# A change to a kernel

A Trainium2 kernel in raw Bass. Each change is traced through the code before it is run; then its result is given, and at the end why.

## The inputs

From the reference program:

~~~python
kernel_name = 'mk_seq_postln_d1_jaxref_r8_218c4b'
~~~

The reference program's inputs, by name, type and shape:

~~~text
L0_attn_x: float32 [16, 256, 128]
L0_attn_ln0_w: float32 [128]
L0_attn_ln0_b: float32 [128]
L0_attn_ln1_w: float32 [128]
L0_attn_ln1_b: float32 [128]
L0_attn_ln2_w: float32 [128]
L0_attn_ln2_b: float32 [128]
L0_attn_time_decay: float32 [128]
L0_attn_time_first: float32 [128]
L0_attn_tmk: float32 [128]
L0_attn_tmv: float32 [128]
L0_attn_tmr: float32 [128]
L0_attn_Wk: float32 [128, 128]
L0_attn_Wv: float32 [128, 128]
L0_attn_Wr: float32 [128, 128]
L0_attn_Wo: float32 [128, 128]
L0_attn_cmk: float32 [128]
L0_attn_cmr: float32 [128]
L0_attn_Wfk: float32 [512, 128]
L0_attn_Wfr: float32 [128, 128]
L0_attn_Wfv: float32 [128, 512]
L0_ffn_Ws1: float32 [128, 512]
L0_ffn_bs1: float32 [512]
L0_ffn_Ws2: float32 [256, 128]
L0_ffn_bs2: float32 [128]
L0_ffn_We1: float32 [12, 128, 768]
L0_ffn_be1: float32 [12, 768]
L0_ffn_We2: float32 [12, 384, 128]
L0_ffn_be2: float32 [12, 128]
L0_ffn_Wr: float32 [128, 12]
L0_ffn_br: float32 [12]
~~~

## The kernel

This version passes the check below. Parts that the changes do not touch are left out, as marked.

~~~python
import concourse.bass as bass
from concourse import mybir
from contextlib import ExitStack
def build(nc, x, out, vecs, rows, sqw, wfk, wfv, wrt, ws1, ws2, we1, we2, be1, be2, bs2):
    F32, BF16 = mybir.dt.float32, mybir.dt.bfloat16
    I32, U32 = mybir.dt.int32, mybir.dt.uint32
    ALU = mybir.AluOpType
    ACT = mybir.ActivationFunctionType
    AX = mybir.AxisListType
    ds = bass.ds
    B, T, C = x.shape
    P = 128
    N = B * T
    NT = N // P
    CT = 4
    CH = NT // CT
    W = CT * P
    SQ = W // T
    E = we1.shape[0]
    HR = we2.shape[1]
    HK = HR // P
    H1 = 2 * HR
    HF = wfk.shape[1] // P
# ... lines 24 to 30 left out
    EPS, NEG, TAU = 1e-5, -1e38, 1.5
# ... lines 32 to 41 left out
    with ctx:
        def sb(name, shape, dt=F32):
            return ctx.enter_context(nc.sbuf_tensor(name, shape, dt))
# ... lines 45 to 54 left out
        sq_sb = sb("sq_sb", [P, 5, C])
# ... lines 56 to 58 left out
        wfv_sb = sb("wfv_sb", [P, HF, C])
# ... lines 60 to 64 left out
        LN1W, LN1B, LN2W, LN2B, DECAY, FIRST, TMK, TMV, TMR, CMK, CMR, BS1 = range(12)
        NB = (E * C + C) // P
        braw = sb("braw", [P, NB])
        bleft = sb("bleft", [P, NB])
        bleft2 = sb("bleft2", [P, NB])
        bpart = [sb(f"bpart{n}", [P, NB], BF16) for n in range(3)]
        B2 = E * C // P
        be1_sb = sb("be1_sb", [E, H1])
        ones_row = sb("ones_row", [1, E])
        of_expert = sb("of_expert", [E, TILES])
        tile_bias = sb("tile_bias", [P, H1 // P, TILES])
# ... lines 76 to 82 stand in the diff
        ones_bf = sb("ones_bf", [P, P], BF16)
        upper = sb("upper", [P, P], BF16)
        lane_i = sb("lane_i", [P, P], I32)
        lane_bf = sb("lane_bf", [P, P], BF16)
        lane_f = sb("lane_f", [P, P])
        part_i = sb("part_i", [P, 1], I32)
        part_f = sb("part_f", [P, 1])
        left_i = sb("left_i", [P, NJ], I32)
# ... lines 91 to 96 left out
        half = sb("half", [P, CT])
        eps4 = sb("eps4", [P, CT])
        minus4 = sb("minus4", [P, CT])
        wait_here = sb("wait_here", [1, 1])
        lg = sb("lg", [P, NT, E])
        block_buffers = ExitStack()
        def tmp(name, shape, dt=F32):
            return block_buffers.enter_context(nc.sbuf_tensor(name, shape, dt))
# ... lines 105 to 111 stand in the diff
        z0w = tmp("z0w", [P, CT, C])
# ... lines 113 to 129 stand in the diff
        x1c = tmp("x1c", [P, CT, C])
        z2 = tmp("z2", [P, CT, C])
        h2T = tmp("h2T", [P, SQ, T + 1])
        d2 = tmp("d2", [P, SQ, T])
        xk2 = tmp("xk2", [P, W])
        kf = tmp("kf", [P, HF, W])
        th2 = tmp("th2", [P, W])
        x2c = tmp("x2c", [P, W])
        s13 = tmp("s13", [P, CT, C])
        x3c = tmp("x3c", [P, CT, C])
        xnc = tmp("xnc", [P, CT, C])
        xnTc = tmp("xnTc", [P, W])
# ... lines 142 to 180 left out
        gsh = sb("gsh", [P, HS, W])
        ash = sb("ash", [P, HS, W])
# ... lines 183 to 193 left out
        before = scratch("before", [1, TILES, E])
# ... lines 195 to 204 left out
        fst = [sb(f"fst{m}", [P, CT, 6]) for m in range(2)]
        fmv = [sb(f"fmv{m}", [P, CT, 2]) for m in range(2)]
        fve = [sb(f"fve{m}", [P, CT]) for m in range(2)]
        fne = [sb(f"fne{m}", [P, CT]) for m in range(2)]
        frs = [sb(f"frs{m}", [P, CT]) for m in range(2)]
        fnm = [sb(f"fnm{m}", [P, CT]) for m in range(2)]
        banks = [ctx.enter_context(nc.psum_tensor(f"bank{i}", [P, 512], F32)) for i in range(8)]
        pk, pv, pr, pT, pf0, pf1, pkv, po = banks
# ... lines 213 to 221 stand in the diff
            s[n] = sem(n)
        first_block = ExitStack()
        block = first_block.enter_context(nc.Block())
        @block.sync
        def _(sp):
            sp.dma_start(x_all[:, 0:CT, :], x_v[:, 0:CT, :]).then_inc(s["x_loaded"], 16)
            sp.dma_start(rows_sb[:, :], rows.partition_broadcast(P)).then_inc(s["w_loaded"], 16)
            sp.dma_start(v_sb[:, :], vecs).then_inc(s["w_loaded"], 16)
            sp.dma_start(sq_sb[:, :, :], sqw.rearrange("s p c -> p s c")).then_inc(s["w_loaded"], 16)
            sp.dma_start(wfk_sb[:, :], wfk).then_inc(s["w_loaded"], 16)
            sp.dma_start(wfv_sb[:, :, :], wfv.rearrange("(j p) c -> p j c", p=P)).then_inc(s["w_loaded"], 16)
            sp.dma_start(wrt_sb[:, :], wrt).then_inc(s["w_loaded"], 16)
            with sp.Fori(1, CH) as c:
# ... lines 235 to 243 left out
            with sp.Fori(0, CH) as c:
                sp.wait_ge(s["xn_ready"], c + 1)
                sp.dma_start(table_v[:, ds(c * CT, CT), :], xnc[:, :, :]).then_inc(s["table_written"], 16)
                sp.wait_ge(s["xnT_ready"], c + 1)
                sp.dma_start(xnT_all[:, ds(c * W, W)], xnTc[:, :]).then_inc(s["xnT_kept"], 16)
        DEPTH = 4
        def pipeline(eng, turn):
            def run(i):
                def at(lag, step, *args):
                    if not isinstance(i, int) or 0 <= i - lag < CH:
                        step(i - lag, *args)
                turn(i, at)
            for i in range(DEPTH):
                run(i)
            with eng.Fori(DEPTH, CH) as i:
# ... lines 259 to 264 stand in the diff
        @block.vector
        def _(v):
            nv = nc.vector
# ... lines 268 to 274 stand in the diff
            nv.memset(ones_row[:, :], 1.0)
            nv.memset(minus4[:, :], -1.0)
            nv.memset(half[:, :], -0.5).then_inc(s["edges"], 1)
            def prepare():
                v.wait_ge(s["w_loaded"], 6 * 16)
                nv.tensor_scalar(dec[:, 1:2], col(CMR), -1.0, 1.0, ALU.mult, ALU.add)
                nv.tensor_scalar(dec[:, 2:5], v_sb[:, TMK:TMR + 1], -1.0, 1.0, ALU.mult, ALU.add).then_inc(s["scaled"], 1)
                v.wait_ge(s["scaled"], 1)
                for n in range(3):
                    nv.tensor_scalar(mixa[:, n, :], sq_sb[:, n, :], col(TMK + n), None, ALU.mult)
# ... lines 285 to 292 stand in the diff
                v.wait_ge(s["iotas"], 1)
                nv.tensor_copy(lane_bf[:, :], lane_i[:, :])
                nv.tensor_copy(lane_f[:, :], lane_i[:, :])
                nv.tensor_copy(part_f[:, :], part_i[:, :])
                nv.tensor_copy(left_bf[:, :], left_i[:, :])
                nv.tensor_copy(thr_f[:, :], thr_i[:, :])
                nv.tensor_copy(keep_first[:, :], keep_i[:, :]).then_inc(s["scaled"], 1)
            def split_biases():
                v.wait_ge(s["expert_w_loaded"], 7 * 16)
                for n, (of, to) in enumerate(((braw, bleft), (bleft, bleft2))):
                    nv.tensor_copy(bpart[n][:, :], of[:, :]).then_inc(s["split"], 1)
                    v.wait_ge(s["split"], 2 * n + 1)
                    nv.tensor_tensor(to[:, :], of[:, :], bpart[n][:, :], ALU.subtract).then_inc(s["split"], 1)
                    v.wait_ge(s["split"], 2 * n + 2)
                nv.tensor_copy(bpart[2][:, :], bleft2[:, :]).then_inc(s["split"], 1)
            def stats(n, tiles, c):
                bn = s["bn" + n]
                for t in range(CT):
                    last = nv.bn_stats(bst[n][:, t, :], tiles[:, t, :])
                last.then_inc(bn, 1)
                v.wait_ge(bn, c * 2 + 1)
                nv.memset(wait_here[:, :], 0.0)
                for t in range(CT):
                    last = nv.bn_aggr(mv[n][:, t, :], bst[n][:, t, :])
                last.then_inc(bn, 1)
            def stats0(c):
                after(v, "nmr0", c)
                v.wait_ge(s["x_loaded"], (c + 1) * 16)
                stats("0", x_all[:, ds(c * CT, CT), :], c)
            def stats1(c):
                after(v, "nmr1", c)
                v.wait_ge(s["x0_ready"], c + 1)
                stats("1", x0_all[:, ds(c * CT, CT), :], c)
            def stats2(c):
                after(v, "nmr2", c)
                v.wait_ge(s["x1_ready"], c + 1)
                stats("2", x1c, c)
            def stats3(c):
# ... lines 331 to 336 stand in the diff
                after(v, "delta_ready", c)
                v.wait_ge(s["k_ready"], c + 1)
                for q in range(SQ):
                    last = nv.tensor_tensor_scan(pp[:, q, 1:T + 1], dec[:, 0:1].to_broadcast([P, T]),
# ... lines 341 to 424 stand in the diff
        def _(a):
            na = nc.scalar
            a.wait_ge(s["w_loaded"], 6 * 16)
            na.activation(dec[:, 5:6], col(DECAY), ACT.Exp).then_inc(s["consts"], 1)
            def apply(n, to, of):
                for t in range(CT):
                    last = na.activation(to[:, t, :], of[:, t, :], ACT.Identity,
                                         bias=nmr[n][:, t:t + 1], scale=rstd[n][:, t:t + 1])
                return last
            def norm0(c):
                a.wait_ge(s["nmr0"], c + 1)
                after(a, "z0w_ready", c)
                apply("0", z0, x_all[:, ds(c * CT, CT), :]).then_inc(s["z0_ready"], 1)
            def norm1(c):
                a.wait_ge(s["nmr1"], c + 1)
                after(a, "hT_psum", c)
                apply("1", z1, x0_all[:, ds(c * CT, CT), :]).then_inc(s["z1_ready"], 1)
            def norm2(c):
                a.wait_ge(s["nmr2"], c + 1)
                after(a, "h2_psum", c)
                apply("2", z2, x1c).then_inc(s["z2_ready"], 1)
            def norm3(c):
                a.wait_ge(s["nmr3"], c + 1)
                after(a, "xnT_psum", c)
                after(a, "table_written", c * 16)
                apply("3", xnc, x3c).then_inc(s["xn_ready"], 1)
            def affine1(c):
                a.wait_ge(s["hT_psum"], c + 1)
                after(a, "r_ready", c)
                na.activation(hT[:, :, 1:T + 1], pT[:, :].rearrange("p (q t) -> p q t", t=T), ACT.Identity,
                              bias=col(LN1B), scale=col(LN1W)).then_inc(s["hT_ready"], 1)
            def affine2(c):
                a.wait_ge(s["h2_psum"], c + 1)
                after(a, "mixed2", c)
                after(a, "r2_ready", c)
                na.activation(h2T[:, :, 1:T + 1], pT[:, :].rearrange("p (q t) -> p q t", t=T), ACT.Identity,
                              bias=col(LN2B), scale=col(LN2W)).then_inc(s["h2_ready"], 1)
            def by_channel(c):
                a.wait_ge(s["xnT_psum"], c + 1)
# ... lines 464 to 479 stand in the diff
                a.wait_ge(s["po_ready"], c + 1)
                na.activation(x1c[:, :, :], po[:, :].rearrange("p (n c) -> p n c", c=C), ACT.Copy).then_inc(s["x1_ready"], 1)
            def gate(c):
                a.wait_ge(s["r_ready"], c + 1)
                after(a, "y_half", c)
                na.activation(th[:, :], pr[:, :], ACT.Tanh, scale=0.5).then_inc(s["th_ready"], 1)
            def gate2(c):
                a.wait_ge(s["r2_ready"], c + 1)
                after(a, "x2_step", c)
                na.activation(th2[:, :], pr[:, :], ACT.Tanh, scale=0.5).then_inc(s["th2_ready"], 1)
            def relu(c, j):
                a.wait_ge(s["fk_ready"], c * HF + j + 1)
                if j < 2:
                    after(a, "kv_ready", c)
                na.activation(kf[:, j, :], pf[j % 2][:, :], ACT.Relu).then_inc(s["relu_done"], 1)
            def square(c, j):
# ... lines 496 to 516 stand in the diff
            pipeline(a, turn)
        def over_deviation(g, ve, nm, rs, nmr_, mv_, step, c, ready):
            ng = nc.gpsimd
            ng.tensor_tensor(ve[:, :], mv_[:, :, 1], eps4[:, :], ALU.add)
            ng.tensor_tensor(nm[:, :], mv_[:, :, 0], minus4[:, :], ALU.mult).then_inc(step, 1)
            g.wait_ge(step, c * 2 + 1)
            ng.tensor_tensor(rs[:, :], ve[:, :], half[:, :], ALU.pow).then_inc(step, 1)
            g.wait_ge(step, c * 2 + 2)
            ng.tensor_tensor(nmr_[:, :], nm[:, :], rs[:, :], ALU.mult).then_inc(ready, 1)
        @block.gpsimd
        def _(g):
            ng = nc.gpsimd
            ng.memset(ident[:, :], 0.0).then_inc(s["pool_consts"], 1)
            g.wait_ge(s["pool_consts"], 1)
            ng.affine_select(out=ident[:, :], in_=ident[:, :], compare_op=ALU.not_equal, fill=1.0,
                             base=0, pattern=[[-1, P]], channel_multiplier=1).then_inc(s["pool_consts"], 1)
            g.wait_ge(s["edges"], 1)
            ng.affine_select(out=upper[:, :], in_=ones_bf[:, :], compare_op=ALU.is_gt, fill=0.0,
                             base=0, pattern=[[1, P]], channel_multiplier=-1)
            ng.iota(lane_i[:, :], pattern=[[1, P]], base=0, channel_multiplier=0)
            ng.iota(part_i[:, :], pattern=[[1, 1]], base=0, channel_multiplier=1)
            ng.iota(left_i[:, :], pattern=[[-1, NJ]], base=NJ, channel_multiplier=0)
# ... lines 539 to 547 stand in the diff
                g.wait_ge(s["z0_ready"], c + 1)
                after(g, "x0_ready", c)
                ng.tensor_tensor(z0w[:, :, :], z0[:, :, :], ln0w.unsqueeze(1).to_broadcast([P, CT, C]),
                                 ALU.mult).then_inc(s["z0w_ready"], 1)
            def shift0(c):
                g.wait_ge(s["z0w_ready"], c + 1)
                ng.tensor_tensor(x0_all[:, ds(c * CT, CT), :], z0w[:, :, :],
                                 ln0b.unsqueeze(1).to_broadcast([P, CT, C]), ALU.add).then_inc(s["x0_ready"], 1)
            def change(c):
                g.wait_ge(s["h2_ready"], c + 1)
                after(g, "mixed2", c)
# ... lines 559 to 566 stand in the diff
            def residual(c):
                g.wait_ge(s["x1_ready"], c + 1)
# ... lines 569 to 583 stand in the diff
        @block.tensor
        def _(t):
            nt = nc.tensor
            t.wait_ge(s["w_loaded"], 6 * 16)
            t.wait_ge(s["mix_w_ready"], 1)
            t.wait_ge(s["pool_consts"], 2)
            t.wait_ge(s["edges"], 1)
            def turned(of):
                for n in range(CT):
                    last = nt.transpose(pT[:, n * P:(n + 1) * P], of[:, n, :], ident[:, :])
                return last
            def bank_free(i, *uses):
                for name, chunks in uses[:1] if not isinstance(i, int) else uses:
                    after(t, name, min(chunks, CH) if isinstance(i, int) else chunks)
            def mixed(c, n, to, name):
                o = to[:, :].rearrange("p (q t) -> p q t", t=T)
                nt.matmul(o, mixa[:, n, :], hT[:, :, 1:T + 1], start=True, stop=False)
                nt.matmul(o, mixb[:, n, :], hT[:, :, 0:T], start=False, stop=True).then_inc(s[name], 1)
            def keys(c):
                t.wait_ge(s["hT_ready"], c + 1)
                after(t, "delta_ready", c)
                mixed(c, 0, pk, "k_ready")
            def values(c):
                t.wait_ge(s["hT_ready"], c + 1)
                after(t, "ev_ready", c)
                mixed(c, 1, pv, "v_ready")
# ... lines 610 to 613 left out
            def turn1(c, i):
                t.wait_ge(s["z1_ready"], c + 1)
                bank_free(i, *turn1_bank(i))
                turned(z1).then_inc(s["hT_psum"], 1)
            def turn2(c, i):
                t.wait_ge(s["z2_ready"], c + 1)
                bank_free(i, *turn2_bank(i))
                turned(z2).then_inc(s["h2_psum"], 1)
            def turn3(c, i):
                t.wait_ge(s["xn_ready"], c + 1)
# ... lines 624 to 638 left out
            def receptance2(c, i):
                t.wait_ge(s["h2_ready"], c + 1)
                bank_free(i, *receptance2_bank(i))
                for n in range(CT):
                    q, at = n * P // T, n * P % T
# ... lines 644 to 646 left out
            def mixed_channels(c):
                t.wait_ge(s["sq_act"], (c + 1) * (HF // 2))
                t.wait_ge(s["sq_pool"], (c + 1) * (HF // 2))
                after(t, "x2_step", c)
                for n in range(CT):
                    for j in range(HF):
                        last = nt.matmul(pkv[:, n * P:(n + 1) * P], kf[:, j, n * P:(n + 1) * P], wfv_sb[:, j, :],
                                         start=j == 0, stop=j == HF - 1)
                last.then_inc(s["kv_ready"], 1)
            def rwkv(c):
                t.wait_ge(s["yT_ready"], c + 1)
                t.wait_ge(s["x0_ready"], c + 1)
                after(t, "x1_ready", c)
                for n in range(CT):
                    to = po[:, n * P:(n + 1) * P]
                    nt.matmul(to, ident[:, :], x0_all[:, ds(c * CT + n, 1), :].rearrange("p a c -> p (a c)"), start=True, stop=False)
                    last = nt.matmul(to, yT[:, n * P:(n + 1) * P], sq_sb[:, 3, :], start=False, stop=True)
                last.then_inc(s["po_ready"], 1)
            def receptance_bank(i):
                return ("th2_ready", i - 1), ("th_ready", i)
            def receptance2_bank(i):
                return ("th_ready", i), ("th2_ready", i - 2)
# ... lines 669 to 713 left out
        def _(sp):
            sp.wait_ge(s["table_written"], CH * 16)
            sp.wait_ge(s["xnT_kept"], CH * 16)
# ... lines 717 to 739 left out
            with sp.Fori(1, CH // YB) as r:
# ... lines 741 to 743 left out
            with sp.Fori(0, CH // 2) as r:
# ... lines 745 to 747 left out
            for b in range(2):
                sp.wait_ge(stored[b], CH // 2 * 16)
# ... lines 750 to 754 left out
        def after2(eng, name, count):
            if not (isinstance(count, int) and count <= 0):
                eng.wait_ge(name if not isinstance(name, str) else s2[name], count)
        def last_stage(eng, step):
            def steps(r):
                for m in range(YB):
                    step(r * YB + m, m, m % 2, r * (YB // 2) + m // 2, r)
            steps(0)
            if CH // YB > 2:
                with eng.Fori(1, CH // YB - 1) as r:
                    steps(r)
            steps(CH // YB - 1)
        def chunk_ahead(c, m, r):
            return None if isinstance(c, int) and c == CH - 1 else (c + 1, (m + 1) % YB, r + (m + 1) // YB)
        def later(c):
            return not (isinstance(c, int) and c == 0)
        @experts.gpsimd
        def _(g):
            ng = nc.gpsimd
            ng.memset(bias_rows[:, BS2:BS2 + C], 0.0).then_inc(s2["rows_zero"], 1)
            ng.memset(bias_rows[:, 0:BS2], 0.0).then_inc(s2["rows_zero"], 1)
            def gather(n):
# ... lines 777 to 780 left out
                ng.indirect_dma_start(xg[n % UX][:, :], None, table,
                                      bass.IndirectOffsetOnAxis(ap=row_in[:, n:n + 1], axis=0)).then_inc(gathered[n % UX], 16)
            def scatter(n):
                g.wait_ge(s2["yo_ready"], n + 1)
                ng.indirect_dma_start(routed, bass.IndirectOffsetOnAxis(ap=row_out[:, n:n + 1], axis=0), yo[n % U][:, :],
                                      None).then_inc(scattered[n % U], 16)
            def shared_act(c):
                for j in range(HS):
                    g.wait_ge(s2["sh_gelu"], c * HS + j + 1)
                    g.wait_ge(s2["sh_raw"], c * HS + j + 1)
                    ng.tensor_tensor(ash[:, j, :], ash[:, j, :], gsh[:, j, :], ALU.mult).then_inc(s2["sh_act"], 1)
            def shared_add(c):
                g.wait_ge(s2["sh_taken"], c + 1)
                ng.tensor_tensor(x_all[:, ds(c * CT, CT), :], x_all[:, ds(c * CT, CT), :],
                                 xn_all[:, ds(c * CT, CT), :], ALU.add).then_inc(s2["sh_added"], 1)
            shared_act(0)
            g.wait_ge(s2["xn_loaded"], 16)
            with g.Fori(1, CH - 2) as c:
                shared_act(c)
                shared_add(c - 1)
            for c in range(CH - 2, CH):
                shared_act(c)
                shared_add(c - 1)
            shared_add(CH - 1)
# ... lines 805 to 810 left out
            def deviation(c, b):
                g.wait_ge(s2["fin_ready"], c * 2 + 2)
                after2(g, "fin_out", c - 1)
                over_deviation(g, fve[b], fne[b], frs[b], fnm[b], fmv[b], s2["fin_pow"], c, s2["fin_nmr"])
            def add_first(c):
                at = ds(c * CT, CT)
                g.wait_ge(s2["first_weighed"], c + 1)
                ng.tensor_tensor(x_all[:, at, :], x_all[:, at, :], y_first[:, at, :], ALU.add).then_inc(s2["first_added"], 1)
            def step(c, m, b, uses, r):
                if later(c):
                    deviation(c - 1, 1 - b)
                if chunk_ahead(c, m, r):
                    add_first(c + 1)
            add_first(0)
            last_stage(g, step)
            deviation(CH - 1, 1)
        @experts.vector
        def _(v):
# ... lines 829 to 834 left out
            def over(ap, n):
                return ap.unsqueeze(2).to_broadcast([P, ap.shape[1], n])
            def under(ap, n):
                return ap.unsqueeze(1).to_broadcast([P, n, ap.shape[1]])
            for k, of in enumerate((lg, lg2)):
                routed_by(nv.tensor_reduce(top[k][:, :], of[:, :, :], AX.X, ALU.max))
                routed_by(nv.tensor_tensor(eq[:, :, :], of[:, :, :], over(top[k][:, :], E), ALU.is_equal))
                routed_by(nv.tensor_tensor(eq[:, :, :], eq[:, :, :], under(keep_first[:, :], NT), ALU.mult))
                routed_by(nv.tensor_reduce(which[:, :], eq[:, :, :], AX.X, ALU.max))
                routed_by(nv.tensor_tensor(pick[k][:, :, :], under(keep_first[:, :], NT), over(which[:, :], E), ALU.is_equal))
                if k == 0:
                    routed_by(nv.scalar_tensor_tensor(lg2[:, :, :], pick[0][:, :, :], -1e30, lg[:, :, :], ALU.mult, ALU.add))
            nv.tensor_tensor(fall[:, :], top[1][:, :], top[0][:, :], ALU.subtract).then_inc(s2["gap_ready"], 1)
            routed_by(nv.tensor_tensor(sel[:, :, :], pick[0][:, :, :], pick[1][:, :, :], ALU.add))
            v.wait_ge(s2["totals_ready"], 1)
            routed_by(nv.tensor_copy(tot[:, :, :], ps_tot[:, 0:NT * E].rearrange("p (n e) -> p e n", e=E)))
            routed_by(nv.tensor_tensor_scan(incl[:, :, :].rearrange("p e n -> p (e n)"),
                                            scan_on[:, :, :].rearrange("p e n -> p (e n)"),
                                            tot[:, :, :].rearrange("p e n -> p (e n)"), 0.0, ALU.mult, ALU.add))
            routed_by(nv.tensor_tensor(more[:, :, :], over(incl[:, :, NT - 1], NT), under(thr_f[:, :], E), ALU.is_gt))
            routed_by(nv.tensor_reduce(ntl[:, :], more[:, :, :], AX.X, ALU.add))
            routed_by(nv.tensor_tensor_scan(cumt[:, :], scan_on[:, 0, 1:E + 1], ntl[:, :], 0.0, ALU.mult, ALU.add))
            routed_by(nv.tensor_tensor(start[:, :], cumt[:, :], ntl[:, :], ALU.subtract))
            routed_by(nv.tensor_scalar(start[:, :], start[:, :], float(P), None, ALU.mult))
            routed_by(nv.tensor_tensor(more[:, :, :], incl[:, :, :], tot[:, :, :], ALU.subtract))
            routed_by(nv.tensor_tensor(more[:, :, :], more[:, :, :], over(start[:, :], NT), ALU.add))
            v.wait_ge(s2["prefix_ready"], 1)
            routed_by(nv.tensor_tensor(sc_pos[:, :, :], ps_pre[:, 0:NT * E].rearrange("p (n e) -> p n e", e=E),
                                       more[:, :, :].rearrange("p e n -> p n e"), ALU.add))
            for k in range(K):
                routed_by(nv.tensor_tensor(eq[:, :, :], pick[k][:, :, :], sc_pos[:, :, :], ALU.mult))
                routed_by(nv.tensor_reduce(slot[:, k, :], eq[:, :, :], AX.X, ALU.add))
# ... lines 867 to 871 left out
            routed_by(nv.tensor_tensor(before[:, :, :], cumt[0:1, :].unsqueeze(1).to_broadcast([1, TILES, E]),
                                       lane_f[0:1, 0:TILES].unsqueeze(2).to_broadcast([1, TILES, E]), ALU.is_le))
            routed_by(nv.tensor_reduce(owner_f[:, :], before[:, :, :], AX.X, ALU.add))
# ... lines 875 to 881 left out
            for lo, hi, at in ((0, U, 0), (U, SPAN, U)):
                routed_by(nv.tensor_tensor(owner_at[:, :, lo:hi], owner[:, at:at + TILES].rearrange("o (g m) -> o g m", m=U)[:, :, 0:hi - lo],
                                           places[:, lo:hi].unsqueeze(1).to_broadcast([1, GROUPS, hi - lo]), ALU.mult))
            for n, (lo, hi) in enumerate(((0, LOW), (LOW, SPAN))):
                routed_by(nv.tensor_reduce(part_of[n][:, :], owner_at[:, :, lo:hi], AX.X, ALU.add))
# ... lines 887 to 890 left out
            routed_by(nv.tensor_scalar(pad_f[:, :], lane_f[:, 0:TILES], float(P), part_f[:, 0:1], ALU.mult, ALU.add))
            nv.tensor_scalar(of_expert[:, :], ps_tot[0:E, 0:TILES], part_f[0:E, 0:1], None,
                             ALU.is_equal).then_inc(s2["of_expert_ready"], 1)
            def map_batch(q, b):
                after2(v, "map_used", q - 1)
                nv.tensor_tensor(oh_lane[b][:, :, :], lane_j[:, ds(q * JB, JB)].unsqueeze(2).to_broadcast([P, JB, P]),
                                 lane_bf[:, :].unsqueeze(1).to_broadcast([P, JB, P]), ALU.is_equal)
                nv.tensor_tensor(oh_tile[b][:, :, :], tile_j[:, ds(q * JB, JB)].unsqueeze(2).to_broadcast([P, JB, TILES]),
                                 lane_bf[:, 0:TILES].unsqueeze(1).to_broadcast([P, JB, TILES]),
                                 ALU.is_equal).then_inc(s2["tiles_step"], 1)
                v.wait_ge(s2["tiles_step"], q + 1)
                nv.tensor_scalar(tile_val[b][:, :, 0, :], oh_tile[b][:, :, :], part_f[:, 0:1], None, ALU.mult)
                nv.tensor_tensor(tile_val[b][:, :, 1, :], oh_tile[b][:, :, :],
                                 left_bf[:, ds(q * JB, JB)].unsqueeze(2).to_broadcast([P, JB, TILES]),
                                 ALU.mult).then_inc(s2["tiles_ready"], 1)
# ... lines 906 to 912 left out
            nv.tensor_scalar(row_f[:, :], ps_map[:, TILES:2 * TILES], -float(P), float(SLOTS), ALU.mult, ALU.add)
            nv.scalar_tensor_tensor(row_pad[:, :], ps_map[:, TILES:2 * TILES], 0.0, pad_f[:, :], ALU.is_equal,
                                    ALU.mult).then_inc(s2["rows_step"], 1)
            v.wait_ge(s2["rows_step"], 1)
            nv.tensor_tensor(row_g[:, :], row_f[:, :], row_pad[:, :], ALU.add).then_inc(s2["rows_step"], 1)
            v.wait_ge(s2["rows_step"], 2)
            nv.tensor_tensor(row_out[:, :], row_g[:, :], ps_map[:, 0:TILES], ALU.add).then_inc(s2["rows_step"], 1)
            v.wait_ge(s2["rows_step"], 3)
            nv.tensor_scalar(row_in[:, :], row_out[:, :], N - 1, None, ALU.bitwise_and).then_inc(s2["rows_ready"], 1)
            def act_of(n):
                for j in range(HK):
                    at = slice(j * P, (j + 1) * P)
# ... lines 925 to 927 left out
                    nv.scalar_tensor_tensor(actT[n % UA][:, at], ps_a[j][:, 0:P], tile_bias[:, j, n:n + 1], gl[n % 2][:, at],
                                            ALU.add, ALU.mult).then_inc(s2["act_ready"], 1)
# ... lines 930 to 940 left out
            routed_by(nv.tensor_scalar(total[:, :], rel[:, :], 1.0, None, ALU.add))
            routed_by(nv.reciprocal(wt[0][:, :], total[:, :]))
            nv.tensor_tensor(wt[1][:, :], rel[:, :], wt[0][:, :], ALU.mult).then_inc(s2["weights_ready"], 1)
            v.wait_ge(s2["weights_ready"], 1)
            def step(c, m, b, uses, r):
                v.wait_ge(y_loaded[m], (r + 1) * 32)
                v.wait_ge(s2["first_added"], c + 1)
                after2(v, "fin_out", c - 1)
                for t in range(CT):
                    last = nv.scalar_tensor_tensor(fin[b][:, t, :], y_second[:, ds(c * CT + t, 1), :].rearrange("p a c -> p (a c)"),
                                                   wt[1][:, ds(c * CT + t, 1)],
                                                   x_all[:, ds(c * CT + t, 1), :].rearrange("p a c -> p (a c)"), ALU.mult, ALU.add)
                last.then_inc(s2["fin_sum"], 1)
                v.wait_ge(s2["fin_sum"], c + 1)
                for t in range(CT):
                    last = nv.bn_stats(fst[b][:, t, :], fin[b][:, t, :])
                last.then_inc(s2["fin_ready"], 1)
                v.wait_ge(s2["fin_ready"], c * 2 + 1)
                nv.memset(wait_here[:, :], 0.0)
                for t in range(CT):
                    last = nv.bn_aggr(fmv[b][:, t, :], fst[b][:, t, :])
                last.then_inc(s2["fin_ready"], 1)
            last_stage(v, step)
        @experts.scalar
        def _(a):
            na = nc.scalar
            def shared(c):
                for j in range(HS):
                    a.wait_ge(s2["sh_gate"], c * HS + j + 1)
                    after2(a, "sh_act", (c - 1) * HS + j + 1)
                    na.activation(gsh[:, j, :], sh_ps[HS + j][:, :], ACT.Gelu, bias=col(BS1 + HS + j)).then_inc(s2["sh_gelu"], 1)
                for j in range(HS):
# ... lines 973 to 975 left out
                    na.activation(ash[:, j, :], sh_ps[j][:, :], ACT.Identity, bias=col(BS1 + j)).then_inc(s2["sh_raw"], 1)
            def shared_take(c):
                a.wait_ge(s2["sh_out"], c + 1)
                na.activation(x_all[:, ds(c * CT, CT), :], sh_y[:, :].rearrange("p (n c) -> p n c", c=C),
                              ACT.Copy).then_inc(s2["sh_taken"], 1)
            shared(0)
            with a.Fori(1, CH) as c:
                shared(c)
                shared_take(c - 1)
            shared_take(CH - 1)
            a.wait_ge(s2["bias_psum"], 1)
            na.activation(tile_bias[:, :, :].rearrange("p j n -> p (j n)"), ps_pre[:, 0:H1 // P * TILES],
                          ACT.Copy).then_inc(s2["bias_ready"], 1)
            a.wait_ge(s2["bias_ready"], 1)
            def take_x(n):
                a.wait_ge(s2["xT_psum"], n + 1)
                after2(a, "up_ready", (n - U + 1) * HK)
                na.activation(xT[n % U][:, :], ps_x[:, 0:P], ACT.Copy).then_inc(s2["xT_ready"], 1)
            def gelu_of(n):
                for j in range(HK):
                    a.wait_ge(s2["gate_ready"], n * HK + j + 1)
                    after2(a, "act_ready", (n - 2) * HK + j + 1)
                    na.activation(gl[n % 2][:, j * P:(j + 1) * P], ps_g[j][:, 0:P], ACT.Gelu,
                                  bias=tile_bias[:, HK + j, n:n + 1]).then_inc(s2["gelu_ready"], 1)
# ... lines 1000 to 1006 left out
            na.activation(rel[:, :], fall[:, :], ACT.Exp, scale=1.0 / TAU).then_inc(s2["fall_exp"], 1)
            def normed(c, b, uses):
                a.wait_ge(s2["fin_nmr"], c + 1)
                after2(a, stored[b], uses * 16)
                for t in range(CT):
                    last = na.activation(fo[b][:, t, :], fin[b][:, t, :], ACT.Identity,
                                         bias=fnm[b][:, t:t + 1], scale=frs[b][:, t:t + 1])
                last.then_inc(s2["fin_out"], 1)
            def weigh(c, m, r):
                a.wait_ge(y_loaded[m], (r + 1) * 32)
                for t in range(CT):
                    row = y_first[:, ds(c * CT + t, 1), :].rearrange("p a c -> p (a c)")
                    last = na.activation(row, row, ACT.Copy, scale=wt[0][:, ds(c * CT + t, 1)])
                last.then_inc(s2["first_weighed"], 1)
            def step(c, m, b, uses, r):
                ahead = chunk_ahead(c, m, r)
                if ahead:
                    weigh(*ahead)
                if later(c):
                    normed(c - 1, 1 - b, uses - (1 - b))
            a.wait_ge(s2["weights_ready"], 1)
            weigh(0, 0, 0)
            last_stage(a, step)
            normed(CH - 1, 1, CH // 2 - 1)
        @experts.tensor
        def _(t):
            nt = nc.tensor
            t.wait_ge(s["expert_w_loaded"], 7 * 16)
            t.wait_ge(s["xnT_kept"], CH * 16)
# ... lines 1036 to 1043 left out
            def shared_in(c, parts=(GATE, UP)):
                for half_, name, free in parts:
                    for j in range(HS):
                        after2(t, free, c * HS - HS + j + 1)
                        nt.matmul(sh_ps[half_ + j][:, :], ws1_sb[:, (half_ + j) * P:(half_ + j + 1) * P],
                                  xnT_all[:, ds(c * W, W)], start=True, stop=True).then_inc(s2[name], 1)
# ... lines 1050 to 1058 left out
            def map_batch(q, b):
                t.wait_ge(s2["tiles_ready"], q + 1)
                for j in range(JB):
                    last = nt.matmul(ps_map[:, 0:2 * TILES], oh_lane[b][:, j, :],
                                     tile_val[b][:, j, :, :].rearrange("p a n -> p (a n)"),
                                     start=isinstance(q, int) and q == 0 and j == 0,
                                     stop=isinstance(q, int) and q == NQ - 1 and j == JB - 1)
# ... lines 1066 to 1101 left out
            LEAD = CH - 2
# ... lines 1103 to 1117 left out
            shared_in(CH - 1)
            shared_out(CH - 2)
            bias_of_tiles()
            pair(0)
            shared_out(CH - 1)
# ... lines 1123 to 1127 left out
            t.wait_ge(s2["sh_gelu"], CH * HS)
            t.wait_ge(s2["sh_raw"], CH * HS)
# ... lines 1130 to 1132 left out
            def group(r):
                for m in range(UX):
# ... lines 1135 to 1139 left out
                    if isinstance(n, int) and n == 0:
                        t.wait_ge(s2["sh_taken"], CH)
                    if not (isinstance(n, int) and n + 2 >= TILES):
                        turn_x((m + 2) % UX, n + 2, r + (m + 2) // UX)
                    if not (isinstance(n, int) and n == 0):
# ... lines 1145 to 1151 left out
def kernel(**inputs):
# ... lines 1153 to 1159 left out
    arrays = {
# ... lines 1161 to 1163 left out
        "sqw": np.stack([a[f"attn_{n}"].T for n in ("Wk", "Wv", "Wr", "Wo", "Wfr")]),
        "wfk": a["attn_Wfk"].T,
        "wfv": a["attn_Wfv"].T,
# ... lines 1167 to 1181 left out
~~~

## The check

Each version is built for the chip and then run in the instruction-level simulator with its race detector on. The run must end, and the outputs must be finite and agree with the reference within bounds. A version can fail by a data race, a semaphore race, a deadlock, NaN or inf, wrong values, a read of memory that it has not written, or a refusal by the build. The simulator fills memory that was never written with NaN and refuses most reads of bytes that still belong to an earlier tile.

## Change 1, to the kernel above

~~~diff
--- before.py
+++ after.py
@@ -76,7 +76,7 @@
         rows_sb = sb("rows_sb", [P, 2 * C + E])
         ln0w, ln0b, br_sb = rows_sb[:, 0:C], rows_sb[:, C:2 * C], rows_sb[:, 2 * C:2 * C + E]
         mix2 = sb("mix2", [P, 2, C])
-        dec = sb("dec", [P, 6])
+        dec = sb("dec", [P, 7])
         def col(n):
             return v_sb[:, n:n + 1]
         ident = sb("ident", [P, P])
@@ -105,7 +105,6 @@
         bst = {n: tmp(f"bst{n}", [P, CT, 6]) for n in "0123"}
         mv = {n: tmp(f"mv{n}", [P, CT, 2]) for n in "0123"}
         veps = {n: tmp(f"veps{n}", [P, CT]) for n in "0123"}
-        negm = {n: tmp(f"negm{n}", [P, CT]) for n in "0123"}
         rstd = {n: tmp(f"rstd{n}", [P, CT]) for n in "0123"}
         nmr = {n: tmp(f"nmr{n}", [P, CT]) for n in "0123"}
         z0 = tmp("z0", [P, CT, C])
@@ -113,17 +112,13 @@
         z1 = tmp("z1", [P, CT, C])
         hT = tmp("hT", [P, SQ, T + 1])
         pp = tmp("pp", [P, SQ, T + 1])
-        ab = tmp("ab", [P, 2, SQ, T + 1])
-        gap = tmp("gap", [P, 2, W])
-        below_p = tmp("below_p", [P, 2, W])
-        below_m = tmp("below_m", [P, 2, W])
-        e_plus = tmp("e_plus", [P, 2, W])
-        e_minus = tmp("e_minus", [P, 2, W])
-        old_in_state, new_in_output = e_plus[:, 0, :], e_plus[:, 1, :]
-        new_in_state, old_in_output = e_minus[:, 0, :], e_minus[:, 1, :]
-        e2v = tmp("e2v", [P, W])
-        new_v = tmp("new_v", [P, W])
-        nd = tmp("nd", [P, 2, W])
+        ba = tmp("ba", [P, 2, W + 1])
+        gap = tmp("gap", [P, W])
+        clipped = tmp("clipped", [P, 4, W])
+        ex = tmp("ex", [P, 6, W])
+        old_in_output, old_in_state, new_in_state, new_in_output = (ex[:, n, :] for n in range(4))
+        dn = tmp("dn", [P, 2, W])
+        gated = tmp("gated", [P, W])
         th = tmp("th", [P, W])
         rec = tmp("rec", [P, W])
         yT = tmp("yT", [P, W])
@@ -213,9 +208,9 @@
         pf = (pf0, pf1)
         s = {}
         for n in ("w_loaded mix_w_ready x_loaded consts pool_consts edges scaled "
-                  "bn0 bn1 bn2 bn3 pow0 pow1 pow2 pow3 nmr0 nmr1 nmr2 nmr3 "
+                  "bn0 bn1 bn2 bn3 var0 var1 var2 var3 pow0 pow1 pow2 pow3 nmr0 nmr1 nmr2 nmr3 "
                   "z0_ready z0w_ready x0_ready z1_ready hT_psum hT_ready k_ready v_ready r_ready "
-                  "pp_ready delta_ready gaps_ready exp_ready ev_ready states_ready rec_ready s13_ready y_half nd_ready den_ready th_ready yT_ready "
+                  "pp_ready delta_ready clipped exp_ready ev_ready states_ready rec_ready s13_ready y_half nd_ready den_ready th_ready yT_ready "
                   "po_ready x1_ready z2_ready h2_psum h2_ready d2_ready mixed2 fk_ready relu_done split "
                   "sq_pool sq_act r2_ready th2_ready kv_ready x2_step x3_ready xn_ready xnT_psum xnT_ready "
                   "logits_psum logits_ready table_written xnT_kept expert_w_loaded iotas").split():
@@ -259,6 +254,9 @@
                 run(i)
             for i in range(CH, CH + DEPTH):
                 run(i)
+        def first_norm(i, k, step, *args):
+            if isinstance(i, int) and 2 * i + k < CH:
+                step(2 * i + k, *args)
         def after(eng, name, count):
             if not (isinstance(count, int) and count <= 0):
                 eng.wait_ge(s[name], count)
@@ -268,7 +266,7 @@
             nv.memset(hT[:, :, 0:1], 0.0)
             nv.memset(h2T[:, :, 0:1], 0.0)
             nv.memset(pp[:, :, 0:1], NEG)
-            nv.memset(ab[:, :, :, 0:1], 0.0)
+            nv.memset(ba[:, :, 0:1], 0.0)
             nv.memset(ones_bf[:, :], 1.0)
             nv.memset(scan_on[:, :, :], 1.0)
             nv.memset(eps4[:, :], EPS)
@@ -285,8 +283,11 @@
                     last = nv.tensor_scalar(mixb[:, n, :], sq_sb[:, n, :], dec[:, 2 + n:3 + n], None, ALU.mult)
                 nv.tensor_scalar(mix2[:, 0, :], sq_sb[:, 4, :], col(CMR), None, ALU.mult)
                 last = nv.tensor_scalar(mix2[:, 1, :], sq_sb[:, 4, :], dec[:, 1:2], None, ALU.mult)
+                nv.tensor_scalar(sq_sb[:, 3, :], sq_sb[:, 3, :], 0.5, None, ALU.mult)
+                last = nv.tensor_scalar(wfv_sb[:, :, :], wfv_sb[:, :, :], 0.5, None, ALU.mult)
                 last.then_inc(s["mix_w_ready"], 1)
                 v.wait_ge(s["consts"], 1)
+                nv.tensor_scalar(dec[:, 6:7], col(FIRST), -1.0, None, ALU.mult)
                 nv.tensor_scalar(dec[:, 0:1], dec[:, 5:6], -1.0, None, ALU.mult).then_inc(s["scaled"], 1)
                 v.wait_ge(s["scaled"], 2)
                 nv.memset(scan_on[:, :, 0:1], 0.0)
@@ -331,6 +332,15 @@
                 after(v, "nmr3", c)
                 v.wait_ge(s["x3_ready"], c + 1)
                 stats("3", x3c, c)
+            def guarded(c, n):
+                after(v, "nmr" + n, c)
+                v.wait_ge(s["bn" + n], c * 2 + 2)
+                nv.tensor_scalar(veps[n][:, :], mv[n][:, :, 1], EPS, None, ALU.add).then_inc(s["var" + n], 1)
+            def shift_of(c, n):
+                v.wait_ge(s["pow" + n], c + 1)
+                after(v, ("z0_ready", "z1_ready", "z2_ready", "xn_ready")[int(n)], c)
+                nv.scalar_tensor_tensor(nmr[n][:, :], mv[n][:, :, 0], -1.0, rstd[n][:, :], ALU.mult,
+                                        ALU.mult).then_inc(s["nmr" + n], 1)
             def by_sequence(ap):
                 return ap.rearrange("p (q t) -> p q t", t=T)
             def maximum(c):
@@ -341,84 +351,88 @@
                                                  pk[:, q * T:(q + 1) * T], NEG, ALU.add, ALU.max)
                 last.then_inc(s["pp_ready"], 1)
             def gaps(c):
-                after(v, "gaps_ready", c)
+                after(v, "clipped", c)
                 v.wait_ge(s["pp_ready"], c + 1)
-                nv.scalar_tensor_tensor(by_sequence(gap[:, 0, :]), pp[:, :, 0:T], dec[:, 0:1], by_sequence(pk[:, :]),
-                                        ALU.add, ALU.subtract)
-                nv.scalar_tensor_tensor(by_sequence(gap[:, 1, :]), by_sequence(pk[:, :]), col(FIRST), pp[:, :, 0:T],
-                                        ALU.add, ALU.subtract).then_inc(s["delta_ready"], 1)
+                nv.tensor_tensor(by_sequence(gap[:, :]), by_sequence(pk[:, :]), pp[:, :, 0:T],
+                                 ALU.subtract).then_inc(s["delta_ready"], 1)
+            def clip(c):
+                after(v, "exp_ready", c)
+                v.wait_ge(s["delta_ready"], c + 1)
+                for n, (edge, op) in enumerate(((dec[:, 6:7], ALU.max), (dec[:, 0:1], ALU.max),
+                                                (dec[:, 0:1], ALU.min), (dec[:, 6:7], ALU.min))):
+                    last = nv.tensor_scalar(clipped[:, n, :], gap[:, :], edge, None, op)
+                last.then_inc(s["clipped"], 1)
             def weigh_v(c):
                 after(v, "states_ready", c)
                 after(v, "den_ready", c)
                 v.wait_ge(s["exp_ready"], c + 1)
                 v.wait_ge(s["v_ready"], c + 1)
-                nv.tensor_tensor(e2v[:, :], new_in_state, pv[:, :], ALU.mult)
-                nv.tensor_tensor(new_v[:, :], new_in_output, pv[:, :], ALU.mult).then_inc(s["ev_ready"], 1)
+                nv.tensor_tensor(ex[:, 4:6, :], ex[:, 2:4, :], pv[:, :].unsqueeze(1).to_broadcast([P, 2, W]),
+                                 ALU.mult).then_inc(s["ev_ready"], 1)
             def states(c):
                 after(v, "nd_ready", c)
                 v.wait_ge(s["ev_ready"], c + 1)
-                for q in range(SQ):
-                    at = slice(q * T, (q + 1) * T)
-                    nv.tensor_tensor_scan(ab[:, 0, q, 1:T + 1], old_in_state[:, at], e2v[:, at], 0.0, ALU.mult, ALU.add)
-                    last = nv.tensor_tensor_scan(ab[:, 1, q, 1:T + 1], old_in_state[:, at], new_in_state[:, at], 0.0,
-                                                 ALU.mult, ALU.add)
-                last.then_inc(s["states_ready"], 1)
+                nv.tensor_tensor_scan(ba[:, 0, 1:W + 1], old_in_state, new_in_state, 0.0, ALU.mult, ALU.add)
+                nv.tensor_tensor_scan(ba[:, 1, 1:W + 1], old_in_state, ex[:, 4, :], 0.0,
+                                      ALU.mult, ALU.add).then_inc(s["states_ready"], 1)
             def carried(c):
                 after(v, "yT_ready", c)
                 v.wait_ge(s["states_ready"], c + 1)
-                for n in range(2):
-                    last = nv.tensor_tensor(by_sequence(nd[:, n, :]), ab[:, n, :, 0:T], by_sequence(old_in_output), ALU.mult)
-                last.then_inc(s["nd_ready"], 1)
+                nv.tensor_tensor(dn[:, :, :], old_in_output.unsqueeze(1).to_broadcast([P, 2, W]), ba[:, :, 0:W],
+                                 ALU.mult).then_inc(s["nd_ready"], 1)
             def one_over(c):
                 after(v, "yT_ready", c)
                 v.wait_ge(s["den_ready"], c + 1)
-                nv.reciprocal(rec[:, :], nd[:, 1, :]).then_inc(s["rec_ready"], 1)
+                nv.reciprocal(rec[:, :], dn[:, 0, :]).then_inc(s["rec_ready"], 1)
             def output(c):
                 v.wait_ge(s["den_ready"], c + 1)
                 v.wait_ge(s["th_ready"], c + 1)
-                after(v, "po_ready", c)
-                nv.scalar_tensor_tensor(yT[:, :], th[:, :], 1.0, nd[:, 0, :], ALU.add, ALU.mult).then_inc(s["y_half"], 1)
-                v.wait_ge(s["y_half"], c + 1)
-                v.wait_ge(s["rec_ready"], c + 1)
-                nv.scalar_tensor_tensor(yT[:, :], yT[:, :], 0.5, rec[:, :], ALU.mult, ALU.mult).then_inc(s["yT_ready"], 1)
+                after(v, "yT_ready", c)
+                nv.scalar_tensor_tensor(gated[:, :], th[:, :], 1.0, dn[:, 1, :], ALU.add, ALU.mult).then_inc(s["y_half"], 1)
             def mix(c):
                 v.wait_ge(s["d2_ready"], c + 1)
                 after(v, "fk_ready", c * HF)
                 nv.scalar_tensor_tensor(by_sequence(xk2[:, :]), d2[:, :, :], col(CMK), h2T[:, :, 0:T],
                                         ALU.mult, ALU.add).then_inc(s["mixed2"], 1)
-            def x3(c):
+            def x2(c):
                 v.wait_ge(s["th2_ready"], c + 1)
                 v.wait_ge(s["kv_ready"], c + 1)
                 after(v, "x3_ready", c)
                 nv.scalar_tensor_tensor(x2c[:, :], th2[:, :], 1.0, pkv[:, :], ALU.add, ALU.mult).then_inc(s["x2_step"], 1)
-                v.wait_ge(s["x2_step"], c + 1)
-                v.wait_ge(s["s13_ready"], c + 1)
-                after(v, "xn_ready", c)
-                nv.scalar_tensor_tensor(x3c[:, :, :].rearrange("p n c -> p (n c)"), x2c[:, :], 0.5,
-                                        s13[:, :, :].rearrange("p n c -> p (n c)"),
-                                        ALU.mult, ALU.add).then_inc(s["x3_ready"], 1)
             def logits(c):
                 v.wait_ge(s["logits_psum"], c + 1)
                 nv.tensor_tensor(lg[:, ds(c * CT, CT), :], pT[:, 0:CT * E].rearrange("p (n e) -> p n e", e=E),
                                  br_sb.unsqueeze(1).to_broadcast([P, CT, E]), ALU.add).then_inc(s["logits_ready"], 1)
             def turn(i, at):
-                at(0, stats0)
+                at(1, shift_of, "1")
+                first_norm(i, 0, stats0)
+                at(4, x2)
+                at(3, stats2)
+                first_norm(i, 0, guarded, "0")
                 if isinstance(i, int) and i == 0:
                     prepare()
                 if isinstance(i, int) and i == 2:
                     split_biases()
-                at(3, stats2)
+                at(3, guarded, "2")
                 at(2, weigh_v)
-                at(4, x3)
+                first_norm(i, 0, shift_of, "0")
+                at(3, shift_of, "2")
+                first_norm(i, 1, stats0)
+                at(2, states)
                 at(4, stats3)
-                at(2, states)
+                first_norm(i, 1, guarded, "0")
                 at(2, carried)
+                at(4, guarded, "3")
                 at(1, maximum)
+                at(4, shift_of, "3")
                 at(3, mix)
                 at(1, gaps)
+                first_norm(i, 1, shift_of, "0")
                 at(2, one_over)
+                at(1, clip)
                 at(2, output)
                 at(0, stats1)
+                at(0, guarded, "1")
                 at(4, logits)
             pipeline(v, turn)
         @block.scalar
@@ -464,16 +478,13 @@
                 after(a, "logits_psum", c)
                 after(a, "xnT_kept", c * 16)
                 na.activation(xnTc[:, :], pT[:, :], ACT.Copy).then_inc(s["xnT_ready"], 1)
-            def below(c):
-                a.wait_ge(s["delta_ready"], c + 1)
-                after(a, "exp_ready", c)
-                na.activation(below_p[:, :, :], gap[:, :, :], ACT.Relu, scale=-1.0)
-                na.activation(below_m[:, :, :], gap[:, :, :], ACT.Relu).then_inc(s["gaps_ready"], 1)
             def factors(c):
-                a.wait_ge(s["gaps_ready"], c + 1)
+                a.wait_ge(s["clipped"], c + 1)
                 after(a, "den_ready", c)
-                na.activation(e_plus[:, :, :], below_p[:, :, :], ACT.Exp, scale=-1.0)
-                na.activation(e_minus[:, :, :], below_m[:, :, :], ACT.Exp, scale=-1.0).then_inc(s["exp_ready"], 1)
+                for n, (scale, shift) in enumerate(((-1.0, dec[:, 6:7]), (-1.0, dec[:, 0:1]), (1.0, dec[:, 5:6]),
+                                                    (1.0, col(FIRST)))):
+                    last = na.activation(ex[:, n, :], clipped[:, n, :], ACT.Exp, bias=shift, scale=scale)
+                last.then_inc(s["exp_ready"], 1)
             def x1(c):
                 after(a, "s13_ready", c)
                 after(a, "z2_ready", c)
@@ -496,21 +507,21 @@
                 a.wait_ge(s["relu_done"], c * HF + j + 1)
                 na.activation(kf[:, j, :], kf[:, j, :], ACT.Square).then_inc(s["sq_act"], 1)
             def turn(i, at):
+                at(2, factors)
                 at(4, relu, 1)
-                at(2, below)
                 at(4, square, 1)
                 at(4, relu, 2)
                 at(4, relu, 3)
                 at(4, square, 3)
-                at(2, factors)
                 at(3, x1)
+                first_norm(i, 0, norm0)
                 at(1, norm1)
                 at(1, affine1)
                 at(3, norm2)
+                first_norm(i, 1, norm0)
                 at(3, affine2)
                 at(2, gate)
                 at(4, norm3)
-                at(0, norm0)
                 at(3, gate2)
                 at(4, by_channel)
                 at(3, relu, 0)
@@ -539,9 +550,9 @@
             ng.iota(thr_i[:, :], pattern=[[P, NT]], base=0, channel_multiplier=0)
             ng.iota(keep_i[:, :], pattern=[[-1, E]], base=E, channel_multiplier=0).then_inc(s["iotas"], 1)
             def deviation(c, n):
-                g.wait_ge(s["bn" + n], c * 2 + 2)
+                g.wait_ge(s["var" + n], c + 1)
                 after(g, ("z0_ready", "z1_ready", "z2_ready", "xn_ready")[int(n)], c)
-                over_deviation(g, veps[n], negm[n], rstd[n], nmr[n], mv[n], s["pow" + n], c, s["nmr" + n])
+                ng.tensor_tensor(rstd[n][:, :], veps[n][:, :], half[:, :], ALU.pow).then_inc(s["pow" + n], 1)
             def weigh0(c):
                 if isinstance(c, int) and c == 0:
                     g.wait_ge(s["w_loaded"], 6 * 16)
@@ -559,8 +570,18 @@
                 ng.tensor_tensor(d2[:, :, :], h2T[:, :, 1:T + 1], h2T[:, :, 0:T], ALU.subtract).then_inc(s["d2_ready"], 1)
             def add_new(c):
                 g.wait_ge(s["nd_ready"], c + 1)
-                ng.tensor_tensor(nd[:, 0, :], nd[:, 0, :], new_v[:, :], ALU.add)
-                ng.tensor_tensor(nd[:, 1, :], nd[:, 1, :], new_in_output, ALU.add).then_inc(s["den_ready"], 1)
+                ng.tensor_tensor(dn[:, :, :], dn[:, :, :], ex[:, 3:6:2, :], ALU.add).then_inc(s["den_ready"], 1)
+            def quotient(c):
+                g.wait_ge(s["rec_ready"], c + 1)
+                g.wait_ge(s["y_half"], c + 1)
+                after(g, "po_ready", c)
+                ng.tensor_tensor(yT[:, :], gated[:, :], rec[:, :], ALU.mult).then_inc(s["yT_ready"], 1)
+            def x3(c):
+                g.wait_ge(s["x2_step"], c + 1)
+                g.wait_ge(s["s13_ready"], c + 1)
+                after(g, "xn_ready", c)
+                ng.tensor_tensor(x3c[:, :, :].rearrange("p n c -> p (n c)"), x2c[:, :],
+                                 s13[:, :, :].rearrange("p n c -> p (n c)"), ALU.add).then_inc(s["x3_ready"], 1)
             def square(c, j):
                 g.wait_ge(s["relu_done"], c * HF + j + 1)
                 ng.tensor_tensor(kf[:, j, :], kf[:, j, :], kf[:, j, :], ALU.mult).then_inc(s["sq_pool"], 1)
@@ -569,15 +590,20 @@
                 after(g, "x3_ready", c)
                 ng.tensor_tensor(s13[:, :, :], x1c[:, :, :], x_all[:, ds(c * CT, CT), :], ALU.add).then_inc(s["s13_ready"], 1)
             def turn(i, at):
-                at(0, deviation, "0")
-                at(4, deviation, "3")
+                first_norm(i, 0, deviation, "0")
+                at(4, x3)
                 at(3, change)
                 at(2, add_new)
-                at(0, weigh0)
-                at(0, shift0)
+                first_norm(i, 0, weigh0)
+                first_norm(i, 0, shift0)
+                first_norm(i, 1, deviation, "0")
+                at(4, deviation, "3")
                 at(3, residual)
                 at(3, square, 0)
                 at(3, square, 2)
+                at(2, quotient)
+                first_norm(i, 1, weigh0)
+                first_norm(i, 1, shift0)
                 at(0, deviation, "1")
                 at(2, deviation, "2")
             pipeline(g, turn)
~~~

### Trace

1. The diff, in its order.
- `dec` grows to 7 columns and `negm` goes.
- `ab`, `below_*`, `e_*`, `e2v`, `new_v`, `nd` give way to `ba`, `clipped`, `ex`, `dn`, `gated`.
- `var0..3` are added, and `gaps_ready` becomes `clipped`.
- `first_norm` runs chunks 2i and 2i+1 at integer turns.
- `prepare` halves `sq_sb[:,3]` and `wfv_sb`, and writes `dec[:,6]`.
- `guarded` and `shift_of` move to Vector, leaving only the `pow` on GpSimd.
- `gaps`, `clip`, `weigh_v`, `states`, `carried`, `output`, `x2` and Vector's turn are rewritten.
- Scalar's `factors` and turn change.
- GpSimd gains `quotient` and `x3`, with a new turn order.

2. Space. With W = 512, old: ab 2W, gap 2W, below 4W, e 4W, e2v and new_v 2W, nd 2W = 16W. New: ba 2W, gap W, clipped 4W, ex 6W, dn 2W, gated W = 16W. The extra columns fall from 2·SQ to 2. `negm` leaves 64 bytes and `dec` adds 4. There is no net growth.

3. Are the four exponentials the same? Let g = k − pp, w = dec0, u = FIRST.
- n=0: exp(−max(g,−u) − u) = exp(−relu(g+u)), old in output.
- n=1: exp(−max(g,w) + w) = exp(−relu(g−w)), old in state.
- n=2: exp(min(g,w) + dec5) with dec5 = −w, new in state.
- n=3: exp(min(g,−u) + u), new in output.
All four equal the removed formulas.

4. One scan now spans all SQ sequences. Does state leak at q·T? There pp is NEG, so g = 1e38, finite. Slices 0 and 1 give exp(−1e38) = 0; slices 2 and 3 give exp(0) = 1. The scan multiplies the earlier state by 0. `carried` reads `ba[..., q*T]`, the previous sequence's last state, and multiplies it by `old_in_output` = 0. The reset holds. Column 0 is set by `nv.memset(ba[:, :, 0:1], 0.0)`.

5. Slots. `ex[:, 4:6]` = `ex[:, 2:4]`·v. `ba[:,0]` scans weights and `ba[:,1]` scans `ex[:,4]`. `ex[:, 3:6:2]` is slots 3 and 5, added to dn 0 (denominator) and dn 1 (numerator). `one_over` reads dn 0 and `output` dn 1. GpSimd's operands are all SBUF; the one PSUM input of `weigh_v` is read by Vector. The dropped 0.5 in `output` is in `sq_sb[:,3]`, which `rwkv` uses; the one in `x3` is in `wfv_sb`. Both are scaled before `mix_w_ready`, which Tensor awaits, and after `w_loaded` reaches 96.

6. `dec[:,6:7]` has no increment of its own. The next Vector instruction increments `scaled`, and `v.wait_ge(s["scaled"], 2)` follows. The Trainium skill's PSUM page states Vector's queue is strict FIFO, and an engine-attached increment fires at completion. Scalar reads it only after `clipped`.

7. Reuse of buffers.
- `factors(c)` overwrites ex 0..3 after `den_ready` c, which follows `nd_ready`, `states_ready` and `ev_ready`, so all readers are done.
- `clip` waits `exp_ready` c; `gaps` waits `clipped` c.
- `carried` overwrites dn after `yT_ready` c; `quotient` increments that only after `rec_ready` and `y_half`, so both dn readers finished. The same wait covers `rec` and `gated`.
- `quotient` waits `po_ready` c before rewriting yT.
- `x2` waits `x3_ready` c for x2c; `x3` waits `xn_ready` c for x3c; `residual` waits `x3_ready` c for s13.
- `pk` is read by `maximum` and `gaps` only, so `delta_ready` still frees it.
Each closes on a printed wait.

8. Statistics. `guarded(c)` waits bn at 2c+2 and, through `nmr` c, the earlier `pow` read of veps. `deviation` waits `var` c+1 and z_ready c, the latter implying both readers of rstd finished. `shift_of` waits `pow` c+1 and z_ready c. `stats(c+1)` waits nmr c+1 before touching mv. Each semaphore has one producing engine.

9. Does `first_norm` cover every chunk? Integer turns 0..3 reach chunks 0..7; turns from CH on add none. A CH of 16 would hang. `pad_f` takes `lane_f[:, 0:TILES]` of a 128-column tensor, and two experts per token need at least 2·NT tiles plus padding. N is a power of two (`N - 1` as a mask), so NT = 64 would need over 128 tiles. NT is at most 32 and CH at most 8: covered.

10. Turn 0: stats0(0), guarded0(0), prepare, shift_of0(0) awaiting pow0 ≥ 1 from GpSimd's first step. GpSimd has issued the iotas already. norm0(0), weigh0(0), shift0(0) follow, then chunk 1 likewise: norm0(1) needs z0w_ready 1. stats1(0) needs x0_ready 1. Nothing circular. In turn 3, chunks 6 and 7 go into the full-sized x0_all.

11. Middle turn i. GpSimd's dev2(i−2) awaits guarded2(i−2) in Vector's turn i+1. Ahead of that are shift_of1(i), fed by dev1(i) placed earlier; x2(i−3), fed by squares placed earlier; and stats2(i−2), fed by x1(i−2) after quotient(i−2), also earlier. GpSimd's x3(i−4) awaits x2(i−4) near Vector's top. Both close.

12. GpSimd's square(i−3, 2) awaits `relu` 2 of chunk i−3, in Scalar's turn i+1 behind factors(i−1). That needs clip(i−1) in Vector's turn i. Before clip, Vector needs pow0, pow3 and den_ready from GpSimd steps ahead of the square, plus yT_ready i−2 from the previous turn. It reaches clip.

13. A new order exists: quotient(i−2) sits behind square(i−3, 2), so rwkv(i−2) must not precede the `fk` 2 matmul of chunk i−3 on Tensor. Tensor's turn is left out. Scalar already issues relu 1..3 before x1 of the next chunk, which fits fk first, but no printed line decides it.

14. Final turns: at CH+3, x2, x3 and dev3 for chunk CH−1 run in the order of step 11; first_norm is empty.

15. Weighing: arithmetic, ownership and space close. The riskiest new access is GpSimd's write of yT, closed by `after(g, "po_ready", c)`. The remaining risk is a hang through the unprinted Tensor order of step 13. The forecast is a pass.

Verdict before the run: it passes the check (chance of passing: 82 in 100).

### Result

The version deadlocked.

~~~text
DeadlockException: Deadlock detected!
simulate(): machine quiescent with 8 timeline(s) still parked — deadlock:
  Core 0: ACT waits for DVE, DVE waits for PL, PL waits for ACT.
  The program has branches, so an instruction said to be still to come may never run.
  Core 0: ACT is stuck at I-924 (EventSemaphore, just before kernel.py:445): nmr0 (Sem119) is 7 and must be >= 8. DVE I-425 (TensorScalarPtr, kernel.py:342) would add 1, but comes 4 instructions after I-419, where DVE is stuck.
  Core 0: DVE is stuck at I-419 (TensorScalarPtr, kernel.py:395): d2_ready (Sem150) is 0 and must be >= 1. PL I-1308 (TensorTensor, kernel.py:570) would add 1, but PL is stuck at it; 4 more instructions would add to it.
  Core 0: PL is stuck at I-1308 (TensorTensor, kernel.py:570): h2_ready (Sem149) is 0 and must be >= 1. ACT I-930 (Activation, kernel.py:474) would add 1, but comes 5 instructions after I-924, where ACT is stuck; 4 more instructions would add to it.
  Core 0: SP is stuck at I-8981 (FusedRegOps, just before kernel.py:241): xn_ready (Sem162) is 0 and must be >= 1. ACT I-1036 (Activation, kernel.py:445) would add 1, but comes 55 instructions after I-924, where ACT is stuck; 4 more instructions would add to it.
  Core 0: PE is stuck at I-1543 (EventSemaphore, just before kernel.py:670): h2_ready (Sem149) is 0 and must be >= 1. ACT I-930 (Activation, kernel.py:474) would add 1, but comes 5 instructions after I-924, where ACT is stuck; 4 more instructions would add to it.
~~~

## Trying a fix

In turn 3, ACT waits before line 445 for `nmr0` >= 8, which stands at 7: this is `norm0(7)`, placed by `first_norm(i, 1, norm0)` ahead of `at(3, affine2)`. DVE is at `mix(0)`, waiting for `d2_ready` 1, with `shift_of(7, "0")` still behind it. PL is at `change(0)`, waiting for `h2_ready` 1, which only `affine2(0)` adds. PL also has `deviation(7, "0")` and `weigh0(6)`, the sources of `pow0` 8 and `z0w_ready` 7, behind `change(0)`. Hoisting the DVE shift alone would therefore still hang. The change's line in the Scalar turn sets this off. A repair has to let `affine2(0)` run before `norm0(7)`; swapping those two Scalar entries cuts all three dependences at once. No other printed turn entry needs the same swap.

~~~diff
--- before.py
+++ after.py
@@ -519,6 +519,6 @@
                 at(1, affine1)
                 at(3, norm2)
+                at(3, affine2)
                 first_norm(i, 1, norm0)
-                at(3, affine2)
                 at(2, gate)
                 at(4, norm3)
~~~

`affine2(0)` releases `change(0)` and `mix(0)`. PL then reaches `weigh0(6)` and `deviation(7, "0")`, and DVE, already past `carried(1)` and `maximum(2)`, needs only `gaps(2)` before the shift, so `nmr0` reaches 8. Turns 0 to 2 keep their order because `affine2` is empty there. No buffer or count changes. What may remain hidden is a later cycle through the left-out Tensor turn, likely around `fk`, `rwkv` and `quotient`, or a later race; neither shows in printed lines. Chance of passing: 82 in 100.

The patched version passed the check.

The pass confirms that this order ends the circular wait and bears out the forecast for the unprinted Tensor turn in the simulator; the patched version was not run on a chip. The swap cures the fault and adds no wait. It gives up only `norm0(7)` ahead of `affine2(0)`. Moving `weigh0(6)`, `deviation(7, "0")` and Vector's `shift_of(7, "0")` ahead of `change(0)` and `mix(0)` would be another place, which no run tested. By the printed turn lists that order opens the circle too, so the try's sentence that a repair has to let `affine2(0)` run before `norm0(7)` is too strict.

## Why change 1 failed

The rule is that each engine takes its own instructions in program order, so a wait holds back everything queued behind it. The message shows it, and the Trainium skill's PSUM page calls the ScalarE, VectorE and GpSimdE queues strict FIFO. Before the change, `at(0, norm0)` stood behind `at(3, affine2)` on Scalar, so its wait for `nmr0` could not hold back the `affine2` of the same turn. A chip would be harmed: it should hang on the same waits (not run).

The trace in hindsight. Step 10 ran turn 0 by hand and passed over turn 3 with "In turn 3, chunks 6 and 7 go into the full-sized x0_all". That looks at space only. In turns 0 to 2 no lag-3 step exists, so `norm0(1)`, `norm0(3)` and `norm0(5)` have in their own turn no `affine2` behind them and no `mix` ahead of their `shift_of`. Turn 3 is the first with both.

Step 11 took a general middle turn but followed only the waits around `deviation`, `x2`, `x3` and `stats2`, with `x1` as the one Scalar step. It never placed Scalar's new `first_norm(i, 1, norm0)` ahead of `at(3, affine2)`. The three printed turn lists, read at i = 3, give the whole circle.

Step 12 does not hold at i = 3. Its list of what Vector needs before `clip` leaves out `d2_ready`, for which `at(3, mix)` waits ahead of `at(1, clip)`. Vector stops there, so "It reaches clip" fails.

Steps 13 and 15 put the remaining hang risk in Tensor's order. The message has PE waiting as a victim, and the patched version passes with Tensor untouched. Step 9's bound of at most 8 chunks holds.

To carry over. When a change reorders steps in a software pipeline and runs some of them ahead, trace every engine's turn list in the first turn where the early steps and the deepest lags they can meet are both active. For each moved wait, check that its producer does not depend on a step queued behind that wait.
